# A change to a kernel

A Trainium2 kernel in raw Bass. Each change is traced through the code before it is run; then its result is given, and at the end why.

## The inputs

From the reference program:

~~~python
kernel_name = 'mk_xattn_seq_d4_seqx_r4_3a11d9'
~~~

The reference program's inputs, by name, type and shape:

~~~text
x: float32 [8, 112, 512]
ctx_1024: float32 [8, 375, 256]
pos_1xS: int32 [1, 112]
mask_BxS_ik0: int32 [8, 112]
mask_BxS2_bk0: bool [8, 375]
L0_xattn_ln_in_w: float32 [512]
L0_xattn_ln_post_attn_w: float32 [512]
L0_xattn_ln_post_cross_w: float32 [512]
L0_xattn_v_qkv: float32 [512, 1536]
L0_xattn_l_qkv: float32 [512, 1536]
L0_xattn_v_dense: float32 [512, 512]
L0_xattn_l_dense: float32 [512, 512]
L0_xattn_cq_w: float32 [512, 256]
L0_xattn_ckv_w: float32 [256, 512]
L0_xattn_cdense_w: float32 [256, 512]
L0_xattn_v_gate: float32 [512, 1376]
L0_xattn_v_up: float32 [512, 1376]
L0_xattn_v_down: float32 [1376, 512]
L0_xattn_l_gate: float32 [512, 1376]
L0_xattn_l_up: float32 [512, 1376]
L0_xattn_l_down: float32 [1376, 512]
L1_xattn_ln_q_g: float32 [512]
L1_xattn_ln_q_b: float32 [512]
L1_xattn_Wq: float32 [512, 1024]
L1_xattn_Wkv: float32 [256, 2048]
L1_xattn_Wo: float32 [1024, 512]
L1_xattn_attn_gate: float32 [1]
L1_xattn_ln_ff_g: float32 [512]
L1_xattn_ln_ff_b: float32 [512]
L1_xattn_W1: float32 [512, 2048]
L1_xattn_W2: float32 [2048, 512]
L1_xattn_ff_gate: float32 [1]
L2_xattn_W_mem: float32 [512, 256]
L2_xattn_W_gate: float32 [512, 1024]
L2_xattn_b_gate: float32 [512]
L2_xattn_norm_w: float32 [512]
L3_xattn_ln_q_g: float32 [512]
L3_xattn_ln_q_b: float32 [512]
L3_xattn_Wq: float32 [512, 1024]
L3_xattn_Wkv: float32 [256, 2048]
L3_xattn_Wo: float32 [1024, 512]
L3_xattn_attn_gate: float32 [1]
L3_xattn_ln_ff_g: float32 [512]
L3_xattn_ln_ff_b: float32 [512]
L3_xattn_W1: float32 [512, 2048]
L3_xattn_W2: float32 [2048, 512]
L3_xattn_ff_gate: float32 [1]
~~~

## The kernel

This version passes the check below. Parts that the changes do not touch are left out, as marked.

~~~python
from contextlib import ExitStack
import concourse.bass as bass
from concourse import mybir
F32 = mybir.dt.float32
F32R = mybir.dt.float32r
U8 = mybir.dt.uint8
I32 = mybir.dt.int32
ALU = mybir.AluOpType
ACT = mybir.ActivationFunctionType
AX_X = mybir.AxisListType.X
P = 128
SCRATCH = 1024
B, S, D = 8, 112, 512
T = B * S
HALF = T // 2
BPH = B // 2
KD = D // P
S2, CC, KEYS = 375, 256, 125
KC = CC // P
CH = S2 // KEYS
NH = 16
ITILES = 11
INNER = 1024
FF = 2048
BLOCKS = 8
SLOT = BLOCKS * P
RAW_RING = 3
RING = 4
# ... lines 29 to 35 stand in the diff
          ("Wq3", 4), ("Wo3", 4), ("ff3", 16)]
STORED0 = {}
N_STORED = 0
for _name, _n in STORED:
# ... lines 40 to 59 left out
def per_batch(L):
    out = []
    for b in range(2, B):
# ... lines 63 to 76 left out
USES = [u for u in WORK if u[1] not in ("q1", "q3") + MASKINGS]
# ... lines 78 to 81 left out
RING_USES = [u for u in SPLITS if u[1][:2] not in ("kv", "ct", "q1", "q3")]
# ... lines 83 to 87 left out
C_ID, C_MEAN, C_ROT, C_COS, C_SIN, C_CAUSAL, C_POS, C_EVEN, C_ODD, C_H4, C_H8, C_END = (
# ... lines 89 to 94 left out
class PoolPlan:
    def __init__(self):
        self.n = 0
        self.count = {"act": 0, "dve": 0}
        self.tiles = {}
        self.order = []
    def add(self, key, who):
        self.count[who] += 1
        self.tiles[key] = (self.n, who, self.count[who])
        self.order.append((who, self.count[who]))
# ... lines 105 to 118 stand in the diff
        self.recip = sem(name + "_recip")
        self.scaled = sem(name + "_scaled")
        self.turned = sem(name + "_turned")
        self.probs_out = sem(name + "_probs_out")
        self.summed = sem(name + "_summed")
        self.out = sem(name + "_out")
        self.k_high = sem(name + "_k_high")
        self.mask_in = [sem(f"{name}_mask_in{i}") for i in range(2)]
        self.masked = sem(name + "_masked")
def build(nc, xT, ctxF, ctxK, kmask, tt, ttT, pos, walls, vecs, gates, consts, outT):
    ctx = ExitStack()
    with ctx:
        place = [SCRATCH + 128]
        def at(name, shape, dt, offset):
            return nc.alloc_sbuf_tensor_at(name, shape, dt, offset=offset)
        def sb(name, shape, dt=F32):
            size = 1 if dt == U8 else 4
            for d in shape[1:]:
                size *= d
            offset = place[0]
            place[0] += -(-size // 32) * 32
            return at(name, shape, dt, offset)
        def sem(name):
            return ctx.enter_context(nc.semaphore(name))
        raw = sb("raw", [P, RAW_RING, SLOT])
        wh = sb("wh", [P, RING, SLOT], F32R)
        wl = sb("wl", [P, RING, SLOT], F32R)
# ... lines 146 to 154 left out
        nh_ = sb("nh", [P, KD, T], F32R)
        nl_ = sb("nl", [P, KD, T], F32R)
        ol8 = at("ol8", [P, INNER // P, T], F32R, o_f)
        fused = at("fused", [P, KD, T], F32, o_f)
        o_q = place[0]
        q1 = sb("q1", [P, INNER // P, T])
        qT = at("qT", [P, KD, T], F32, o_q)
        kT = at("kT", [P, KD, T], F32, o_q + 4 * KD * T)
        qch = at("qch", [P, KC, T], F32R, o_q)
        qcl = at("qcl", [P, KC, T], F32R, o_q + 4 * KC * T)
        kv0h = at("kv0h", [P, KC * 2 * CC], F32R, o_q + 8 * KC * T)
        kv0l = at("kv0l", [P, KC * 2 * CC], F32R, o_q + 8 * KC * T + 8 * KC * CC)
        oh8 = at("oh8", [P, INNER // P, T], F32R, o_q)
        hw = at("hw", [P, KC, T], F32, o_q)
        pc = at("pc", [P, KC, T], F32, o_q + 4 * KC * T)
        mc = at("mc", [P, KD, T], F32, o_q + 8 * KC * T)
        o_k = place[0]
        kk = sb("kk", [P, 2, 2, 376], F32R)
        v1 = sb("v1", [P, 2, CH, 2 * P])
        ctxt = at("ctxt", [P, 4, CH * CC], F32, o_k)
        place[0] = max(place[0], o_k + 4 * 4 * CH * CC)
        o_c = place[0]
        ctxh = sb("ctxh", [P, 2, KC, 376], F32R)
        ctxl = sb("ctxl", [P, 2, KC, 376], F32R)
        ctxb = at("ctxb", [P, 2, KC, 376], F32, o_c)
        mask8 = sb("mask8", [S, 2, S2], U8)
        maskf = sb("maskf", [S, 2, S2])
        vm = sb("vm", [P, B, S])
        vml = sb("vml", [P, B, S])
        vmT = sb("vmT", [S, 2, B])
        o_s = place[0]
# ... lines 186 to 197 stand in the diff
        sinT = sb("sinT", [P, S])
        gate_in = sb("gate_in", [P, 4])
        gate_t = sb("gate_t", [P, 4])
        o_p = place[0]
        pick = sb("pick", [P, S])
        onehot = at("onehot", [S, S], F32, o_p)
        nmin = sb("nmin", [S, NPROB])
        rsum = sb("rsum", [S, NPROB])
        rinv = sb("rinv", [S, NPROB])
# ... lines 207 to 217 stand in the diff
        probs = [probs_t[:, i, :] for i in range(NPROB)]
        probsT = [probsT_t[:, i, :] for i in range(NTURN)]
        psum = ctx.enter_context(nc.psum_tensor("psum", [P, 8, 512], F32))
        def pool_bank(n):
# ... lines 222 to 226 left out
        pv_bank = psum[:, 7, :]
        ident = cst[:, C_ID:C_ID + P]
        mean_w = cst[:, C_MEAN:C_MEAN + P]
        rot_w = cst[:, C_ROT:C_ROT + P]
        causal = cst[0:S, C_CAUSAL:C_CAUSAL + S]
# ... lines 232 to 262 left out
        chain = sem("chain")
# ... lines 264 to 267 left out
        sq_used = sem("sq_used")
        summed_up = sem("summed_up")
        std_used = sem("std_used")
        normed = sem("normed")
# ... lines 272 to 280 stand in the diff
        order = [(nn, half) for nn in range(5) for half in range(2)] + [
            (5, 0), (6, 0), (5, 1), (6, 1), (7, 0), (7, 1)]
        turn_of = {key: i for i, key in enumerate(order)}
        ln_turn = {key: i for i, key in enumerate([o for o in order if NORMS[o[0]][0] == "ln"])}
        split_turn = {key: i for i, key in enumerate([o for o in order if o[0] != 5])}
        def norm_done(eng, nn, half, k=KD - 1):
            eng.wait_ge(normed, turn_of[nn, half] * KD + k + 1)
        def tile_done(eng, key):
            _, who, count = plan.tiles[key]
            eng.wait_ge(emptied[who], count)
        def hcols(half):
            return slice(half * HALF, (half + 1) * HALF)
        def bcols(b):
            return slice(b * S, (b + 1) * S)
# ... lines 295 to 301 left out
        def qk_order(hooks):
            seq = []
            for group in range(2):
                for half in range(2):
                    for m in range(4 * group, 4 * group + 4):
# ... lines 307 to 383 left out
        def keys_of(i):
            return kk[:, i % 3] if i % 3 < 2 else kk2
        block = ctx.enter_context(nc.Block())
        @block.tensor
        def _(pe):
# ... lines 389 to 394 left out
            def product(out, pairs):
                for i, (lhsT, rhs) in enumerate(pairs):
                    last = nc.tensor.matmul(out, lhsT, rhs, start=(i == 0), stop=(i == len(pairs) - 1))
                return last
            def product3(out, quads):
                n = len(quads)
                for i, (ah, al, bh, bl) in enumerate(quads):
                    nc.tensor.matmul(out, ah, bh, start=(i == 0), stop=False)
                    nc.tensor.matmul(out, ah, bl, start=False, stop=False)
                    last = nc.tensor.matmul(out, al, bh, start=False, stop=(i == n - 1))
                return last
            def product3_early(out, quads, nn, half):
# ... lines 407 to 411 left out
                for i, (ah, al, bh, bl) in enumerate(quads):
                    norm_done(pe, nn, half, i)
                    last = nc.tensor.matmul(out, ah, bl, start=False, stop=(i == n - 1))
# ... lines 415 to 443 left out
            def stage(name, rhs_of, nblocks, who, mpc, ready=None, nn=None):
# ... lines 445 to 448 left out
                for j, it in enumerate(seq):
# ... lines 450 to 461 left out
                    for e in range(len(who)):
# ... lines 463 to 466 left out
                        if name in PLAIN:
                            last = product(out, [(w[:, blk[i]], rhs_of(half, i)) for i in range(nblocks)])
                        else:
                            quads = [(w[0][:, blk[i]], w[1][:, blk[i]], *rhs_of(half, i)) for i in range(nblocks)]
                            if nn is not None and first and e == 0:
                                last = product3_early(out, quads, nn, half)
                            else:
                                last = product3(out, quads)
                        last.then_inc(tile_ready, 1)
# ... lines 476 to 481 left out
            def mlp(name, nn):
                nt = HIDDEN[name]
                def down(half, i):
# ... lines 485 to 498 left out
                    for m in range(KD):
# ... lines 500 to 503 left out
                        last = nc.tensor.matmul(out, w[1][:, blk], ah, start=False, stop=(i == nt - 1))
                    last.then_inc(acc_step, 1)
# ... lines 506 to 508 left out
                for j, it in enumerate(items):
# ... lines 510 to 514 left out
                    src = [(nh_[:, k, hcols(half)], nl_[:, k, hcols(half)]) for k in range(KD)]
                    for e in range(2 if name == "mlp" else 1):
# ... lines 517 to 519 left out
                        if m == 0 and e == 0:
                            last = product3_early(pool_bank(n)[:, 0:HALF], quads, nn, half)
                        else:
                            last = product3(pool_bank(n)[:, 0:HALF], quads)
                        last.then_inc(tile_ready, 1)
# ... lines 525 to 530 left out
            def project(a, kind, i, part):
# ... lines 532 to 536 left out
                w = [t[:, 0:KC * 2 * width].rearrange("p (k n) -> p k n", k=KC) for t in both_w]
# ... lines 538 to 542 left out
                if kind == "K":
                    cols = slice(g * P, (g + 1) * P)
                    last = product3(pool_bank(n)[:, 0:376], [(w[0][:, k, cols], w[1][:, k, cols], c[0][:, k, :], c[1][:, k, :])
                                                             for k in range(KC)])
                else:
                    cols = slice(width + g * 2 * P, width + (g + 1) * 2 * P)
                    for j in ((0, 1), (2,))[part]:
                        keys = slice(j * KEYS, (j + 1) * KEYS)
                        last = product3(pool_bank(n)[0:KEYS, j % 2 * 2 * P:(j % 2 + 1) * 2 * P],
                                        [(c[0][:, k, keys], c[1][:, k, keys], w[0][:, k, cols], w[1][:, k, cols])
                                         for k in range(KC)])
                last.then_inc(tile_ready, 1)
            def scores(a, s):
                b, h = s // a.nh, s % a.nh
                out = s_bank(s)[:, 0:a.nk]
                if a is att_self:
                    ops = [(qm[:, b % 2, h // 4, h % 4, :], kT[:, h // 4, bcols(b)])]
                elif a is att_c0:
                    q = [qmx[:, b % 2, i, h // 8, h % 8, :] for i in range(2)]
                    k = [kk[:, s // 8 % 2, i, :] for i in range(2)]
                    ops = [(*q, *k)]
# ... lines 564 to 574 stand in the diff
                        pe.wait_ge(laid_out, b + 1)
                    elif a is att_2:
                        pe.wait_ge(ctx2_in[b % 2], 16 * (b // 2 + 1))
                        tile_done(pe, ("mem", 1, 1))
                    elif a is att_c0:
                        pe.wait_ge(laid_out, B + b + 1)
                if a.mask == "keys" and s % 8 == 0:
                    pe.wait_ge(split_l, SPLIT_NO[0, "q" + a.name[-1], s // 8] + 1)
                if a.k_heads and s % a.k_heads == 0:
                    tile_done(pe, (a.name, "K", s // a.k_heads, 0))
                if s >= 2:
                    pe.wait_ge(a.maxed if a.mask else a.exped, s - 1)
                if a is att_c0:
                    product3(s_bank(s)[:, 0:376], ops).then_inc(a.scored, 1)
                elif a.k_heads:
                    product(s_bank(s)[:, 0:376], ops).then_inc(a.scored, 1)
                else:
                    product(out, ops).then_inc(a.scored, 1)
            def turn(a, s):
                g = s // a.group
                pe.wait_ge(a.scaled, s + 1)
                if g >= 2 and s % a.group == 0:
                    pe.wait_ge(a.probs_out, g - 1)
                for c in range(a.chunks):
                    o = (s % a.group + c) * S
# ... lines 600 to 636 stand in the diff
                    begin_tile(("vproj", b, e), ("act", "dve")[e])
                n = plan.n - 1
                h_, l_ = chunk("v", 2 * e + k // 2)
                cols = slice((k % 2) * D, (k % 2) * D + D)
                out = pool_bank(n)[0:S, :]
                high, low = nh_[:, k, bcols(b)], nl_[:, k, bcols(b)]
                nc.tensor.matmul(out, high, h_[:, cols], start=(k == 0), stop=False)
                nc.tensor.matmul(out, high, l_[:, cols], start=False, stop=False)
                last = nc.tensor.matmul(out, low, h_[:, cols], start=False, stop=(k == KD - 1))
                if k == KD - 1:
                    last.then_inc(tile_ready, 1)
                    if b == B - 1:
# ... lines 649 to 655 stand in the diff
                            project(a, *unit)
                        if a is att_self and s % 2 == 0 and s // NH + 1 < B:
# ... lines 658 to 665 stand in the diff
            def rotate(i):
                pe.wait_ge(raw_qk, i + 1)
                n = begin_tile(("rot", i), "dve")
                nc.tensor.matmul(pool_bank(n)[:, 0:HALF], rot_w, scr[:, i % 2, :],
# ... lines 670 to 675 left out
            attention(att_self)
            stage("dense", nhl, KD, ("dve", "dve"), 1,
                  ready=lambda half, m: pe.wait_ge(att_self.out, att_self.steps // 4))
            for unit in projected(att_c0, -1):
                project(att_c0, *unit)
            stage("cq", nhl, KD, ("dve",), 2, nn=1)
            attention(att_c0)
            stage("cdense", nhl, KC, ("dve",), 4, ready=lambda half, m: pe.wait_ge(att_c0.out, att_c0.steps // 8))
            mlp("mlp", 2)
            for L, a, nq, nf in ((1, att_1, 3, 4), (3, att_3, 6, 7)):
                for unit in projected(a, -1):
                    project(a, *unit)
# ... lines 688 to 694 stand in the diff
                          ready=lambda half, m: pe.wait_ge(acc_used, mlp_out("ff1", half) + KD))
                    attention(att_2)
                    stage("memT", lambda half, i: pc[:, i, hcols(half)], KC, ("act",), 4,
                          ready=lambda half, m: pe.wait_ge(att_2.out, B))
                    stage("gate", lambda half, i: (x if i < KD else mc)[:, i % KD, hcols(half)], 8, ("act",), 1,
                          ready=lambda half, m: tile_done(pe, ("memT", 1, KD - 1)))
        @block.scalar
        def _(act):
            given = [0]
            def empty(key):
                n, who, count = plan.tiles[key]
                given[0] += 1
                assert who == "act" and count == given[0]
                act.wait_ge(tile_ready, n + 1)
                return pool_bank(n)
            def norm_part(nn, half, part):
                kind, wname, bname, e = NORMS[nn]
                if part == "s":
                    for k in range(KD):
# ... lines 714 to 716 left out
                        elif k < KD - 1:
                            act.wait_ge(centred, ln_turn[nn, half] * (KD - 1) + k + 1)
                        else:
                            tile_done(act, ("mean", nn, half))
                        if i >= 2:
                            act.wait_ge(sq_used, i - 1)
                        src = norm_src(nn)[:, k, hcols(half)] if kind == "rms" else xc[:, k, :]
                        nc.scalar.activation(sq[:, i % 2, :], src, ACT.Square).then_inc(sq_ready, 1)
# ... lines 725 to 739 left out
            def stage(name, each):
                for it in SEQ[name]:
# ... lines 742 to 747 left out
                    elif each:
                        each(it[1], it[2])
            def context(a, b):
                if a is att_2:
                    act.dma_start(ctxb[:, b % 2, :, 0:S2], ctxF[b]).then_inc(ctx2_in[b % 2], 16)
                elif a.mask == "keys":
# ... lines 754 to 756 left out
            def project(a, kind, i, part):
                if kind == "K":
# ... lines 759 to 761 left out
                    if i >= a.k_slots:
                        act.wait_ge(a.scored, a.k_heads * (i - a.k_slots + 1))
                    if a is att_c0:
                        nc.scalar.copy(kk[:, i % 2, 0, :], bank[:, 0:376]).then_inc(a.k_high, 1)
                    else:
                        for h in range(2):
                            own = slice(64 * h, 64 * h + 64)
                            last = nc.scalar.copy(keys_of(i)[own, h, :], bank[own, 0:376])
                        last.then_inc(a.k_high, 1)
# ... lines 771 to 777 stand in the diff
            def attention(a):
                for s in range(a.steps + LAG):
                    if s < a.steps:
                        act.wait_ge(a.maxed, s + 1)
                        if s >= NPROB:
                            act.wait_ge(a.turned, s - NPROB + 1)
                        src = masked_s[s % 2][:, 0:a.nk] if a.mask else s_bank(s)[:, 0:a.nk]
                        nc.scalar.activation(probs[s % NPROB][:, 0:a.nk], src, ACT.Exp, scale=-1.0,
                                             bias=nmin[:, s % NPROB:s % NPROB + 1],
                                             accum_out=rsum[:, s % NPROB:s % NPROB + 1]).then_inc(a.exped, 1)
                        for unit in projected(a, s):
                            project(a, *unit)
                        if a is att_self and s % 8 == 7 and s // NH + 1 < B:
                            values(s // NH + 1, s % NH // 8)
                        if a.mask == "keys" and s % NH == NH - 1 and s // NH + 2 < B:
                            context(a, s // NH + 2)
                        if a is att_2 and s + 2 < B:
                            context(a, s + 2)
                    t = s - LAG
                    if t >= 0 and t % a.group == a.group - 1:
# ... lines 798 to 808 stand in the diff
            for half in range(2):
                act.dma_start(x[:, :, hcols(half)], xT[:, :, hcols(half)]).then_inc(x_in[half], 16)
            act.dma_start(gate_in[:, :], gates.partition_broadcast(P)).then_inc(gate_in_s, 16)
            act.wait_ge(eps_done, 2)
# ... lines 813 to 817 left out
            def values(b, e):
# ... lines 819 to 821 left out
                if b >= 2:
                    tile_done(act, ("vproj", b - 2, 1))
# ... lines 824 to 826 left out
            attention(att_self)
            stage("dense", None)
            for unit in projected(att_c0, -1):
                project(att_c0, *unit)
# ... lines 831 to 839 left out
            def hidden(name):
                nt = HIDDEN[name]
                def high(g, src):
# ... lines 843 to 846 left out
                    nc.scalar.copy(hid_h[:, g % 2, :], src).then_inc(hid_high, 1)
                def each(half, m):
                    g = hid_no(name, half, m)
                    if name == "mlp" and m >= 1:
                        high(g - 1, scr[:, 2 + (g - 1) % 2, :])
                    bank = empty((name, half, m, 0))
                    if name == "mlp":
# ... lines 854 to 856 left out
                        if m == nt - 1:
                            high(g, scr[:, 2 + g % 2, :])
                    else:
# ... lines 860 to 862 left out
                        tile_done(act, (name, half, m, 0))
                        high(g, scr[:, g % 2, :])
                return each
            stage("mlp", hidden("mlp"))
            for L, a in ((1, att_1), (3, att_3)):
                for unit in projected(a, -1):
                    project(a, *unit)
                def wq(half, m, L=L):
                    bank = empty((f"Wq{L}", half, m))
                    nc.scalar.mul(q1[:, m, hcols(half)], bank[:, 0:HALF], -0.125).then_inc(emptied["act"], 1)
                stage(f"Wq{L}", wq)
                attention(a)
# ... lines 875 to 881 stand in the diff
                stage(f"ff{L}", hidden(f"ff{L}"))
                if L == 1:
                    def memp(half, m):
# ... lines 885 to 887 left out
                    attention(att_2)
                    act.wait_ge(att_1.masked, B)
                    for b in range(2):
                        context(att_3, b)
# ... lines 892 to 905 left out
        def _(dve):
            given = [0]
            links = [0]
            def link(ins):
                links[0] += 1
                ins.then_inc(chain, 1)
                return links[0]
# ... lines 913 to 922 left out
            def norm_part(nn, half, part):
# ... lines 924 to 926 left out
                if part == "a":
                    sum_free(nn, half, "m")
                    x_ready(dve, nn, half, 0)
                    for k in range(1, KD):
                        x_ready(dve, nn, half, k)
                        ins = nc.vector.tensor_add(total[:, :], x[:, 0, cols] if k == 1 else total[:, :], x[:, k, cols])
                        if k < KD - 1:
                            dve.wait_ge(chain, link(ins))
# ... lines 935 to 954 left out
                elif part == "f":
# ... lines 956 to 963 left out
                    for k in range(KD + 1):
                        if k < KD:
                            if kind == "rms":
                                x_ready(dve, nn, half, k)
                            src = x[:, k, cols] if kind == "rms" else xc[:, k, :]
                            nc.vector.scalar_tensor_tensor(xc[:, k, :], src, w[:, k:k + 1], rstd[:, :],
                                                           ALU.mult, ALU.mult).then_inc(nraw, 1)
                        if k >= 1:
                            j = k - 1
                            dve.wait_ge(nhigh, split_turn[nn, half] * KD + j + 1)
                            high = nh_[:, j, cols].bitcast(F32)
                            if kind == "rms":
                                ins = nc.vector.tensor_sub(nl_[:, j, cols], xc[:, j, :], high)
                            else:
                                bias = vec[:, VECS.index(bname), j:j + 1]
                                ins = nc.vector.scalar_tensor_tensor(nl_[:, j, cols], xc[:, j, :], bias, high,
                                                                     ALU.add, ALU.subtract)
                            ins.then_inc(normed, 1)
            def stage(name, each):
                for it in SEQ[name]:
                    if it[0] == "norm":
                        norm_part(*it[1:])
                    elif each and it[0] == "tile":
                        each(it[1], it[2])
            def residual(name, gate=None):
                def each(half, m):
                    bank = empty((name, half, m))
                    xs = x[:, m, hcols(half)]
                    if gate is None:
                        ins = nc.vector.tensor_add(xs, bank[:, 0:HALF], xs)
                    else:
                        ins = nc.vector.scalar_tensor_tensor(xs, bank[:, 0:HALF], gate_t[:, gate:gate + 1], xs,
                                                             ALU.mult, ALU.add)
# ... lines 997 to 1019 stand in the diff
            def project(a, kind, i, part):
                if kind == "V":
                    return
                bank = empty((a.name, kind, i, part))
                dve.wait_ge(a.k_high, i + 1)
                if a is att_c0:
                    last = nc.vector.tensor_sub(kk[:, i % 2, 1, :], bank[:, 0:376], kk[:, i % 2, 0, :].bitcast(F32))
                else:
                    for h in range(2):
                        own, other = slice(64 * h, 64 * h + 64), slice(64 - 64 * h, 128 - 64 * h)
                        last = nc.vector.tensor_sub(keys_of(i)[other, h, :], bank[own, 0:376],
                                                    keys_of(i)[own, h, :].bitcast(F32))
                last.then_inc(emptied["dve"], 1)
            def values(b, e):
                if not e:
                    return
                bank = empty(("vproj", b, 1))
                tile_done(dve, ("vproj", b, 0))
# ... lines 1038 to 1044 stand in the diff
                        nc.vector.reciprocal(rinv[:, r % NPROB:r % NPROB + 1], rsum[:, r % NPROB:r % NPROB + 1])\
                            .then_inc(a.recip, 1)
                    if s < a.steps:
                        b, h = s // a.nh, s % a.nh
                        col = nmin[:, s % NPROB:s % NPROB + 1]
                        dve.wait_ge(a.scored, s + 1)
                        if a.mask:
                            if a.mask == "keys" and h == 0:
# ... lines 1053 to 1058 left out
                            m = causal if a.mask == "causal" else maskf[:, b % 2, :]
                            nc.vector.tensor_tensor_reduce(out=masked_s[s % 2][:, 0:a.nk], in0=s_bank(s)[:, 0:a.nk],
                                                           in1=m, scale=1.0, scalar=BIG, op0=ALU.add, op1=ALU.min,
                                                           accum_out=col).then_inc(a.maxed, 1)
                        else:
# ... lines 1064 to 1070 stand in the diff
                        values(r // NH + 1, r % NH // 8)
# ... lines 1072 to 1080 stand in the diff
            nc.vector.memset(eps[:, 0:1], 1e-6).then_inc(eps_done, 1)
            nc.vector.memset(eps[:, 1:2], 1e-5).then_inc(eps_done, 1)
            posf = scr[0:S, 1, 0:S]
            wrap = scr[0:S, 2, 128:128 + S]
            dve.wait_ge(pos_in, 16)
            dve.wait_ge(cst_in, 16)
            dve.wait_ge(chain, link(nc.vector.tensor_copy(posf, scr[0:S, 3, 0:S].bitcast(I32))))
            dve.wait_ge(chain, link(nc.vector.tensor_scalar(wrap, posf, 0.0, float(S), ALU.is_lt, ALU.mult)))
            dve.wait_ge(chain, link(nc.vector.tensor_add(posf, posf, wrap)))
            dve.wait_ge(chain, link(nc.vector.tensor_scalar(wrap, posf, 0.0, float(S - 1), ALU.max, ALU.min)))
            nc.vector.tensor_scalar(onehot[:, :], wrap, cst[0:S, C_POS:C_POS + 1], None, ALU.is_equal)\
                .then_inc(onehot_done, 1)
            tti = vself[:, 0:T].bitcast(I32).rearrange("p (b s) -> p b s", b=B)
            one = vself[:, T:2 * T].rearrange("p (b s) -> p b s", b=B)
            dve.wait_ge(tt_in, 16)
            link(nc.vector.tensor_scalar(one, tti, 1.0, None, ALU.is_equal))
            link(nc.vector.memset(vm[:, :, :], 0.0))
            dve.wait_ge(chain, links[0])
            dve.wait_ge(chain, link(nc.vector.tensor_mul(vm[:, :, 0:S - 1], one[:, :, 0:S - 1], one[:, :, 1:S])))
            link(nc.vector.tensor_scalar(vml[:, :, :], vm[:, :, :], -1.0, 1.0, ALU.mult, ALU.add))
            dve.wait_ge(ttT_in, 16)
            ttf = scr[0:S, 2, 0:2 * B]
            tti2 = scr[0:S, 2, 2 * B:4 * B].bitcast(I32)
            dve.wait_ge(chain, link(nc.vector.tensor_scalar(ttf, tti2, 1.0, None, ALU.is_equal)))
            nc.vector.tensor_mul(vmT[:, 0, :], ttf[:, 0:B], ttf[:, B:2 * B]).then_inc(vmT_done, 1)
# ... lines 1106 to 1108 left out
            def part_of(name, half, m, e, scale, out):
# ... lines 1110 to 1112 left out
                dve.wait_ge(chain, n)
                dve.sem_inc(emptied["dve"], 1)
            def rope(i):
# ... lines 1116 to 1130 left out
                dve.wait_ge(chain, links[0])
# ... lines 1132 to 1149 left out
            def dense(half, m):
                xs = x[:, m, hcols(half)]
                for e in range(2):
# ... lines 1153 to 1155 left out
                    if e == 0:
                        dve.wait_ge(chain, link(ins))
# ... lines 1158 to 1171 left out
            def hidden(name, gate=None):
                nt = HIDDEN[name]
                def low(g, src):
                    dve.wait_ge(hid_high, g + 1)
                    nc.vector.tensor_sub(hid_l[:, g % 2, :], src, hid_h[:, g % 2, :].bitcast(F32)).then_inc(hid_low, 1)
                def each(half, m):
                    g = hid_no(name, half, m)
                    if name == "mlp":
# ... lines 1180 to 1183 left out
                        dve.wait_ge(chain, link(nc.vector.tensor_mul(scr[:, g % 2, :], scr[:, g % 2, :], mine)))
# ... lines 1185 to 1196 left out
                    if m == nt - 1:
                        dve.wait_ge(acc_step, g + 1)
                        for k in range(KD):
# ... lines 1200 to 1202 left out
                            else:
                                ins = nc.vector.scalar_tensor_tensor(xs, acc, gate_t[:, gate:gate + 1], xs,
# ... lines 1205 to 1209 left out
            for L, a in ((1, att_1), (3, att_3)):
# ... lines 1211 to 1216 left out
                if L == 1:
# ... lines 1218 to 1220 left out
                    def fuse(half, m):
# ... lines 1222 to 1225 left out
                        dve.wait_ge(chain, link(nc.vector.tensor_mul(t, scr[:, i % 2, :], mc[:, m, cols])))
# ... lines 1227 to 1229 left out
        def _(pool):
            def projected_all(a, b):
                return 1 + max(plan.tiles[a.name, "K", (b + 1) * NH // a.k_heads - 1, 0][0],
                               plan.tiles[a.name, "V", (b + 1) * NH // a.v_heads - 1, 1][0])
            def slot(u):
# ... lines 1235 to 1237 left out
                if name[:3] == "ctx":
# ... lines 1239 to 1241 left out
                    if c < 2 and a is att_3:
                        pool.wait_ge(att_2.scored, B)
                    if c >= 2:
                        pool.wait_ge(tile_ready, projected_all(a, c - 2))
                    src = raw[:, n % RAW_RING, 0:KC * S2].rearrange("p (k n) -> p k n", k=KC)
                    return src, ctxh[:, c % 2, :, 0:S2], ctxl[:, c % 2, :, 0:S2]
                chunk_raw = raw[:, n % RAW_RING, :]
                if name == "kv0":
                    pool.wait_ge(att_self.scored, att_self.steps)
                    return chunk_raw, kv0h[:, :], kv0l[:, :]
                if name[:2] == "kv":
                    if name == "kv1":
                        pool.wait_ge(att_c0.scored, att_c0.steps)
                    else:
                        pool.wait_ge(tile_ready, projected_all(att_1, B - 1))
                    cols = slice(c * SLOT, (c + 1) * SLOT)
# ... lines 1258 to 1262 left out
            steps = [0]
            def split_queries(u):
# ... lines 1265 to 1267 left out
                tile_done(pool, ("W" + name, b // BPH, 7))
                if i == 0:
                    norm_done(pool, {"q1": 3, "q3": 6}[name], 1)
                if i >= 2:
                    pool.wait_ge(ATT[name[-1]].scored, 8 * (i - 1))
                def step(ins):
                    steps[0] += 1
                    ins.then_inc(q_step, 1)
                    pool.wait_ge(q_step, steps[0])
                if n_split >= 1:
                    pool.wait_ge(split_l, n_split)
                for h in range(2):
                    own, other = slice(64 * h, 64 * h + 64), slice(64 - 64 * h, 128 - 64 * h)
                    src = q1[own, 4 * g:4 * g + 4, bcols(b)]
                    step(nc.gpsimd.tensor_scalar(qd[own, i % 2, h], src, 1.0, 1.0, ALU.mult, ALU.mult))
# ... lines 1283 to 1291 stand in the diff
                if name == "mself":
                    pool.wait_ge(rope_done, 8)
                    if b >= 2:
                        pool.wait_ge(att_self.scored, NH * (b - 1))
# ... lines 1296 to 1302 stand in the diff
                    work = [(qmx[:, b % 2, i, :, j, :], t[:, :, bcols(b)].bitcast(F32), C_H8 + j)
                            for j in range(8) for i, t in enumerate((qch, qcl))]
                for dst, src, col in work:
                    last = nc.gpsimd.tensor_scalar(dst, src, cst[:, col:col + 1], None, ALU.mult)
                last.then_inc(laid_out, 1)
            pool.wait_ge(cst_in, 16)
            for u in WORK:
# ... lines 1310 to 1314 left out
                if u[1] in ("q1", "q3"):
# ... lines 1316 to 1318 left out
                src, high, low = slot(u)
                nc.gpsimd.tensor_scalar(high, src, 1.0, 1.0, ALU.mult, ALU.mult).then_inc(split_h, 1)
                pool.wait_ge(split_h, n + 1)
                nc.gpsimd.tensor_tensor(low, src, high.bitcast(F32), ALU.subtract).then_inc(split_l, 1)
        @block.sync
        def _(sp):
            sp.dma_start(scr[0:S, 3, 0:S].bitcast(I32), pos.partition_broadcast(S)).then_inc(pos_in, 16)
            sp.dma_start(cst[:, :], consts).then_inc(cst_in, 16)
            sp.dma_start(vself[:, 0:T].bitcast(I32), tt.partition_broadcast(P)).then_inc(tt_in, 16)
            sp.dma_start(scr[0:S, 2, 2 * B:4 * B].bitcast(I32), ttT).then_inc(ttT_in, 16)
            for n, (use, name, c) in enumerate(USES):
                if n >= RAW_RING:
                    last = USES[n - RAW_RING]
                    if last[1] in PLAIN:
                        sp.wait_ge(*chunk_last[last])
                    else:
                        sp.wait_ge(split_l, SPLIT_NO[last] + 1)
                if name[:3] == "ctx":
                    src = ctxF[c].rearrange("p k n -> p (k n)")
                    sp.dma_start(raw[:, n % RAW_RING, 0:KC * S2], src).then_inc(raw_in[n % RAW_RING], 16)
# ... lines 1339 to 1433 left out
    after = np.concatenate([types[1:], np.zeros_like(types[:1])])
# ... lines 1435 to 1456 left out
~~~

## The check

Each version is built for the chip and then run in the instruction-level simulator with its race detector on. The run must end, and the outputs must be finite and agree with the reference within bounds. A version can fail by a data race, a semaphore race, a deadlock, NaN or inf, wrong values, a read of memory that it has not written, or a refusal by the build. The simulator fills memory that was never written with NaN and refuses most reads of bytes that still belong to an earlier tile. The race detector takes semaphore waits and drains, with what follows from them, as order. Queue order serves between TensorE's matmuls and transposes, except in the row-tile case below; on another engine it does not order a compute instruction's write after an earlier compute instruction's read, whatever the distance. It also counts as data races, when nothing orders them, two engines on one PSUM bank and 32-partition quadrant, reads included; two matmuls from different row tiles of one tiling mode into one bank and quadrant; and two Pool instructions in which different Q7 cores both read or both write the same 16 partitions, the cores being counted from each operand's start partition. A wait on an engine's compute instruction covers its earlier compute instructions. Most reads of SBUF or PSUM bytes last written under another tensor's name are refused, padding included.

## Change 1, to the kernel above

~~~diff
--- before.py
+++ after.py
@@ -29,7 +29,7 @@
 BIG = 3.4028234663852886e38
 LAG = 2
 NPROB = 3
-NTURN = 3
+NTURN = 5
 POOL = 3
 STORED = [("qk", 8), ("v", 4), ("dense", 4), ("kv0", 1), ("cq", 1), ("cdense", 1), ("gu", 22), ("down", 11),
           ("kv1", 4), ("Wq1", 4), ("Wo1", 4), ("kv3", 4), ("ff1", 16), ("mem", 1), ("memT", 1), ("gate", 4),
@@ -105,14 +105,15 @@
         self.n += 1
         return self.n - 1
 class Attention:
-    def __init__(self, name, nh, nk, group, pvgroup, mask, k_heads, v_heads, sem):
-        self.name, self.nh, self.nk, self.group, self.pvgroup, self.mask = name, nh, nk, group, pvgroup, mask
+    def __init__(self, name, nh, nk, group, outgroup, mask, k_heads, v_heads, sem):
+        self.name, self.nh, self.nk, self.group, self.outgroup, self.mask = name, nh, nk, group, outgroup, mask
         self.chunks = 1 if nk <= P else CH
         self.kw = nk // self.chunks
         self.steps = B * nh
         self.k_heads, self.v_heads = k_heads, v_heads
         self.k_slots = 3 if mask == "keys" else 2
-        self.pvlag = LAG + group + 1
+        self.quad = min(4, nh)
+        self.turn_w = max(group, self.chunks) * S
         self.scored = sem(name + "_scored")
         self.maxed = sem(name + "_maxed")
         self.exped = sem(name + "_exped")
@@ -186,12 +187,15 @@
         scr = sb("scr", [P, 4, HALF])
         xc = sb("xc", [P, KD, HALF])
         qd = at("qd", [P, 2, 2, 4, S], F32R, o_s)
-        ql = at("ql", [P, 2, 4, S], F32R, o_s + 4 * 16 * S)
-        kk2 = at("kk2", [P, 2, 376], F32R, o_s + 6 * 16 * S)
+        ql = at("ql", [P, 2, 2, 4, S], F32R, o_s + 4 * 16 * S)
+        o_n = place[0]
         sq = sb("sq", [P, 2, HALF])
         total = sb("total", [P, HALF])
         std = sb("std", [P, HALF])
         rstd = sb("rstd", [P, HALF])
+        probsT_t = at("probsT_t", [P, NTURN, 4 * S], F32, o_n)
+        assert 4 * NTURN * 4 * S <= place[0] - o_n
+        kk2 = sb("kk2", [P, 2, 376], F32R)
         cst = sb("cst", [P, C_END])
         vec = sb("vec", [P, len(VECS), KD])
         cosT = sb("cosT", [P, S])
@@ -207,11 +211,11 @@
         eps = sb("eps", [P, 2])
         o_a = place[0]
         masked_t = sb("masked_t", [S, 2, S2])
-        probs_t = sb("probs_t", [S, NPROB, S2])
-        probsT_t = sb("probsT_t", [P, NTURN, 4 * S])
+        probs_t = sb("probs_t", [S, NPROB, 376])
         hid_h = at("hid_h", [P, 2, HALF], F32R, o_a)
         hid_l = at("hid_l", [P, 2, HALF], F32R, o_a + 8 * HALF)
         vtmp = at("vtmp", [S, 2, D], F32, o_s)
+        print('PLACE', place[0])
         assert place[0] <= 229344, place[0]
         vS = vself[0:S, :].rearrange("p (b d) -> p b d", b=B)
         masked_s = [masked_t[:, i, :] for i in range(2)]
@@ -272,9 +276,9 @@
         centred = sem("centred")
         att_self = Attention("self", NH, S, 4, 4, "causal", 0, 0, sem)
         att_c0 = Attention("cross0", NH, S2, 1, 8, None, 8, 16, sem)
-        att_1 = Attention("cross1", NH, S2, 1, 2, "keys", 2, 4, sem)
+        att_1 = Attention("cross1", NH, S2, 1, 4, "keys", 2, 4, sem)
         att_2 = Attention("memory", 1, S2, 1, 1, None, 0, 0, sem)
-        att_3 = Attention("cross3", NH, S2, 1, 2, "keys", 2, 4, sem)
+        att_3 = Attention("cross3", NH, S2, 1, 4, "keys", 2, 4, sem)
         ATT = {"0": att_c0, "1": att_1, "3": att_3}
         plan = PoolPlan()
         chunk_last = {}
@@ -564,11 +568,9 @@
                 elif a is att_2:
                     ops = [(hw[:, k, bcols(b)], ctxb[:, b % 2, k, 0:S2]) for k in range(KC)]
                 else:
-                    r = slice(64 * (h % 2), 64 * (h % 2) + 64)
-                    both_q, low_q = qd[:, s // 8 % 2, h % 2, h // 2 % 4, :], ql[r, s // 8 % 2, h // 2 % 4, :]
-                    t = keys_of(s // 2)
-                    k = t[:, h % 2, :]
-                    ops = [(both_q, k), (low_q, t[r, h % 2, :])]
+                    high_q, low_q = [t[:, s // 8 % 2, h % 2, h // 2 % 4, :] for t in (qd, ql)]
+                    k = keys_of(s // 2)[:, h % 2, :]
+                    ops = [(high_q, k), (low_q, k)]
                 if h == 0:
                     if a is att_self:
                         pe.wait_ge(rope_done, 16)
@@ -600,37 +602,48 @@
                     last = nc.tensor.transpose(t_bank(g)[0:a.kw, o:o + S],
                                                probs[s % NPROB][:, c * a.kw:(c + 1) * a.kw], ident[0:S, 0:S])
                 last.then_inc(a.turned, 1)
-            def weigh(a, s):
-                b, h = s // a.nh, s % a.nh
-                g = s // a.group
-                pe.wait_ge(a.probs_out, g + 1)
-                if a is att_self and h == 0:
+            def weigh(a, u):
+                s0 = u * a.quad
+                b, h0 = s0 // a.nh, s0 % a.nh
+                p = s0 // a.outgroup
+                pe.wait_ge(a.probs_out, (u + 1) * a.quad // a.group)
+                if a is att_self and h0 == 0:
                     tile_done(pe, ("vproj", b, 1))
-                if a.v_heads and s % a.v_heads == 0:
-                    tile_done(pe, (a.name, "V", s // a.v_heads, 1))
-                if s % a.pvgroup == 0 and s >= a.pvgroup:
-                    pe.wait_ge(a.out, s // a.pvgroup)
-                pT = probsT[g % NTURN]
-                if a is att_self:
-                    last = nc.tensor.matmul(pv_bank[32 * (h % 4):32 * (h % 4) + 32, 0:S], vS[:, b, 32 * h:32 * h + 32],
-                                            pT[0:S, (h % 4) * S:(h % 4 + 1) * S], start=True, stop=True)
-                elif a is att_c0:
-                    j = h // 2
-                    o = 32 * (j % 4)
-                    for c in range(CH):
-                        last = nc.tensor.matmul(pv_bank[o:o + 32, h % 2 * S:(h % 2 + 1) * S], v1[0:KEYS, b % 2, c, 32 * j:32 * j + 32],
-                                                pT[0:KEYS, c * S:(c + 1) * S], start=(c == 0), stop=(c == CH - 1))
-                elif a is att_2:
+                if a.v_heads and s0 % a.v_heads == 0:
+                    tile_done(pe, (a.name, "V", s0 // a.v_heads, 1))
+                if s0 % a.outgroup == 0 and p >= 2:
+                    pe.wait_ge(a.out, p - 1)
+                o_pv = p % 2 * 2 * S
+                if a is att_2:
                     pe.wait_ge(ctxt_in[b % 4], 16 * (b // 4 + 1))
+                    pT = probsT[s0 % NTURN]
                     for e in range(KC):
-                        last = product(pv_bank[:, e * S:(e + 1) * S],
+                        last = product(pv_bank[:, o_pv + e * S:o_pv + (e + 1) * S],
                                        [(ctxt[0:KEYS, b % 4, c * CC + e * P:c * CC + (e + 1) * P], pT[0:KEYS, c * S:(c + 1) * S])
                                         for c in range(CH)])
-                else:
-                    o, ov = 64 * (h % 2), 64 * (h % 4)
+                    last.then_inc(a.summed, 1)
+                    return
+                if a is att_self:
+                    pT = probsT[u % NTURN]
+                    for j in range(4):
+                        h = h0 + j
+                        last = nc.tensor.matmul(pv_bank[32 * j:32 * j + 32, o_pv:o_pv + S], vS[:, b, 32 * h:32 * h + 32],
+                                                pT[0:S, j * S:(j + 1) * S], start=True, stop=True)
+                    last.then_inc(a.summed, 1)
+                    return
+                for pair in ((0, 2), (1, 3)) if a is att_c0 else ((0, 1), (2, 3)):
                     for c in range(CH):
-                        last = nc.tensor.matmul(pv_bank[o:o + 64, 0:S], v1[0:KEYS, s // 4 % 2, c, ov:ov + 64],
-                                                pT[0:KEYS, c * S:(c + 1) * S], start=(c == 0), stop=(c == CH - 1))
+                        for i in pair:
+                            h = h0 + i
+                            pT = probsT[(s0 + i) % NTURN][0:KEYS, c * S:(c + 1) * S]
+                            if a is att_c0:
+                                o, w, ov, col = 32 * (h // 2 % 4), 32, 32 * (h // 2), h % 2
+                            else:
+                                o, w, ov, col = 64 * (h % 2), 64, 64 * (h % 4), h // 2 % 2
+                            slot = s0 // a.v_heads % 2
+                            last = nc.tensor.matmul(pv_bank[o:o + w, o_pv + col * S:o_pv + (col + 1) * S],
+                                                    v1[0:KEYS, slot, c, ov:ov + w], pT,
+                                                    start=(c == 0), stop=(c == CH - 1))
                 last.then_inc(a.summed, 1)
             def values(b, e, k):
                 if k == 0:
@@ -649,7 +662,7 @@
                         for c in (2 * e, 2 * e + 1):
                             chunk_last[(0, "v", c)] = (tile_ready, plan.n)
             def attention(a):
-                for s in range(a.steps + a.pvlag):
+                for s in range(a.steps + LAG + 2):
                     if s < a.steps:
                         scores(a, s)
                         for unit in projected(a, s):
@@ -658,8 +671,9 @@
                             values(s // NH + 1, s % NH // 8, s % 8 // 2)
                     if 0 <= s - LAG < a.steps:
                         turn(a, s - LAG)
-                    if s >= a.pvlag:
-                        weigh(a, s - a.pvlag)
+                    w = s - LAG - 1
+                    if 0 <= w < a.steps and w % a.quad == a.quad - 1:
+                        weigh(a, w // a.quad)
             pe.wait_ge(cst_in, 16)
             def nhl(half, i):
                 return nh_[:, i, hcols(half)], nl_[:, i, hcols(half)]
@@ -688,7 +702,7 @@
                 stage(f"Wq{L}", nhl, KD, ("act",), 2, nn=nq)
                 attention(a)
                 stage(f"Wo{L}", lambda half, i: (oh8[:, i, hcols(half)], ol8[:, i, hcols(half)]), 8, ("dve",), 1,
-                      ready=lambda half, m, a=a: pe.wait_ge(a.out, a.steps // 2))
+                      ready=lambda half, m, a=a: pe.wait_ge(a.out, a.steps // a.outgroup))
                 mlp(f"ff{L}", nf)
                 if L == 1:
                     stage("mem", lambda half, i: x[:, i, hcols(half)], KD, ("act",), 2,
@@ -771,7 +785,7 @@
                     return
                 bank = empty((a.name, kind, i, part))
                 if i >= 2:
-                    act.wait_ge(a.summed, a.v_heads * (i - 1))
+                    act.wait_ge(a.summed, a.v_heads * (i - 1) // a.quad)
                 w = (2, 1)[part] * 2 * P
                 dst = v1[0:KEYS, i % 2, 2 * part:2 * part + (2, 1)[part], :]
                 nc.scalar.copy(dst.rearrange("p c n -> p (c n)"), bank[0:KEYS, 0:w]).then_inc(emptied["act"], 1)
@@ -798,11 +812,12 @@
                         g = t // a.group
                         act.wait_ge(a.turned, t + 1)
                         if g >= NTURN:
-                            act.wait_ge(a.summed, (g - NTURN + 1) * a.group)
+                            act.wait_ge(a.summed, (g - NTURN) * a.group // a.quad + 1)
                         w = max(a.group, a.chunks) * S
                         nc.scalar.copy(probsT[g % NTURN][0:a.kw, 0:w], t_bank(g)[0:a.kw, 0:w]).then_inc(a.probs_out, 1)
-                        if a is att_2 and NTURN <= g and g - NTURN + 4 < B:
-                            key_major(g - NTURN + 4)
+                        if a is att_2 and 3 <= g < B - 1:
+                            act.wait_ge(a.summed, g - 2)
+                            key_major(g + 1)
             def key_major(b):
                 act.dma_start(ctxt[0:KEYS, b % 4, :], ctxK[b]).then_inc(ctxt_in[b % 4], 16)
             act.dma_start(vec[:, :, :], vecs).then_inc(vec_in, 16)
@@ -875,7 +890,7 @@
                 if L == 1:
                     for b in range(2):
                         context(att_2, b)
-                    act.wait_ge(att_1.summed, att_1.steps)
+                    act.wait_ge(att_1.summed, att_1.steps // att_1.quad)
                     for b in range(4):
                         key_major(b)
                 stage(f"Wo{L}", None)
@@ -997,23 +1012,29 @@
                     ins.then_inc(emptied["dve"], 1)
                 return each
             def out_group(a, p):
-                dve.wait_ge(a.summed, (p + 1) * a.pvgroup)
-                s = p * a.pvgroup
+                dve.wait_ge(a.summed, (p + 1) * a.outgroup // a.quad)
+                s = p * a.outgroup
                 b, h = s // a.nh, s % a.nh
+                o = p % 2 * 2 * S
                 if a is att_2:
-                    nc.vector.tensor_copy(pc[:, :, bcols(b)], pv_bank[:, 0:KC * S].rearrange("p (e s) -> p e s", e=KC))\
+                    nc.vector.tensor_copy(pc[:, :, bcols(b)], pv_bank[:, o:o + KC * S].rearrange("p (e s) -> p e s", e=KC))\
                         .then_inc(a.out, 1)
                     return
-                t = h // a.pvgroup
-                src = pv_bank[:, 0:S]
+                if a.mask == "keys":
+                    src = pv_bank[:, o:o + 2 * S].rearrange("p (t s) -> p t s", t=2)
+                    high = oh8[:, h // 2:h // 2 + 2, bcols(b)]
+                    dve.wait_ge(chain, link(nc.vector.tensor_copy(high, src)))
+                    nc.vector.tensor_sub(ol8[:, h // 2:h // 2 + 2, bcols(b)], src, high.bitcast(F32)).then_inc(a.out, 1)
+                    return
+                t = h // a.outgroup
+                src = pv_bank[:, o:o + S]
                 if a is att_c0:
                     src = pick[:, :]
-                    dve.wait_ge(chain, link(nc.vector.tensor_scalar(src, pv_bank[:, 0:S], cst[:, C_EVEN:C_EVEN + 1], None,
+                    dve.wait_ge(chain, link(nc.vector.tensor_scalar(src, pv_bank[:, o:o + S], cst[:, C_EVEN:C_EVEN + 1], None,
                                                                     ALU.mult)))
-                    dve.wait_ge(chain, link(nc.vector.scalar_tensor_tensor(src, pv_bank[:, S:2 * S], cst[:, C_ODD:C_ODD + 1],
+                    dve.wait_ge(chain, link(nc.vector.scalar_tensor_tensor(src, pv_bank[:, o + S:o + 2 * S], cst[:, C_ODD:C_ODD + 1],
                                                                            src, ALU.mult, ALU.add)))
-                high = (nh_ if a in (att_self, att_c0) else oh8)[:, t, bcols(b)]
-                low = (nl_ if a in (att_self, att_c0) else ol8)[:, t, bcols(b)]
+                high, low = nh_[:, t, bcols(b)], nl_[:, t, bcols(b)]
                 n = link(nc.vector.tensor_copy(high, src))
                 dve.wait_ge(chain, n)
                 nc.vector.tensor_sub(low, src, high.bitcast(F32)).then_inc(a.out, 1)
@@ -1038,7 +1059,10 @@
                 nc.vector.scalar_tensor_tensor(vS[:, b, :], bank[0:S, :], vmT[:, 1, b:b + 1], vtmp[:, b % 2, :],
                                                ALU.mult, ALU.add).then_inc(emptied["dve"], 1)
             def attention(a):
-                for s in range(a.steps + a.pvlag):
+                if a.nk == S2:
+                    dve.wait_ge(chain, link(nc.vector.memset(probs_t[:, :, S2:S2 + 1], 0.0)))
+                wide = a.nk + a.nk % 2
+                for s in range(a.steps + LAG + 2):
                     r = s - 1
                     if 0 <= r < a.steps:
                         dve.wait_ge(a.exped, r + 1)
@@ -1064,7 +1088,7 @@
                             nc.vector.tensor_reduce(col, s_bank(s)[:, 0:a.nk], AX_X, ALU.min).then_inc(a.maxed, 1)
                     if 0 <= r < a.steps:
                         dve.wait_ge(a.recip, r + 1)
-                        pr = probs[r % NPROB][:, 0:a.nk]
+                        pr = probs[r % NPROB][:, 0:wide]
                         nc.vector.tensor_scalar(pr, pr, rinv[:, r % NPROB:r % NPROB + 1], None, ALU.mult)\
                             .then_inc(a.scaled, 1)
                     if a is att_self and 0 <= r < a.steps and r % 8 == 7 and r // NH + 1 < B:
@@ -1072,9 +1096,9 @@
                     if 0 <= r < a.steps:
                         for unit in projected(a, r):
                             project(a, *unit)
-                    w = s - a.pvlag
-                    if w >= 0 and w % a.pvgroup == a.pvgroup - 1:
-                        out_group(a, w // a.pvgroup)
+                    w = s - LAG - 2
+                    if 0 <= w < a.steps and w % a.outgroup == a.outgroup - 1:
+                        out_group(a, w // a.outgroup)
             for t in (ctxh, ctxl):
                 for b in range(2):
                     nc.vector.memset(t[:, b, :, S2:S2 + 1].bitcast(F32), 0.0).then_inc(pad_done, 1)
@@ -1283,9 +1307,10 @@
                     step(nc.gpsimd.tensor_scalar(qd[other, i % 2, h], src, 1.0, 1.0, ALU.mult, ALU.mult))
                 nc.gpsimd.sem_inc(split_h, 1)
                 for h in range(2):
-                    own = slice(64 * h, 64 * h + 64)
-                    step(nc.gpsimd.tensor_tensor(ql[own, i % 2], q1[own, 4 * g:4 * g + 4, bcols(b)],
-                                                 qd[own, i % 2, h].bitcast(F32), ALU.subtract))
+                    own, other = slice(64 * h, 64 * h + 64), slice(64 - 64 * h, 128 - 64 * h)
+                    src, high = q1[own, 4 * g:4 * g + 4, bcols(b)], qd[own, i % 2, h].bitcast(F32)
+                    step(nc.gpsimd.tensor_tensor(ql[own, i % 2, h], src, high, ALU.subtract))
+                    step(nc.gpsimd.tensor_tensor(ql[other, i % 2, h], src, high, ALU.subtract))
                 nc.gpsimd.sem_inc(split_l, 1)
             def lay_out(u):
                 _, name, b = u
@@ -1296,7 +1321,7 @@
                     work = [(qm[:, b % 2, :, j, :], qT[:, :, bcols(b)], C_H4 + j) for j in range(4)]
                 else:
                     if b == 0:
-                        pool.wait_ge(att_self.summed, att_self.steps)
+                        pool.wait_ge(att_self.summed, att_self.steps // att_self.quad)
                     tile_done(pool, ("cq", b // BPH, 1))
                     if b >= 2:
                         pool.wait_ge(att_c0.scored, NH * (b - 1))
~~~

### Trace

**1. The hunks in order.**
- `NTURN` goes 3 to 5.
- `pvgroup` becomes `outgroup`, `pvlag` goes, and `quad=min(4,nh)` arrives.
- `ql` gets a second `h` axis. `probsT_t` moves onto `sq/total/std/rstd`, and `kk2` gets its own space.
- `probs_t` widens to 376.
- `att_1` and `att_3` use outgroup 4.
- `scores` uses full 128-row `ql`.
- `weigh` runs once per quad and alternates column halves of `pv_bank` (bank 7).
- The PE loop lag changes.
- Waits on `out` and `summed` are rescaled, as is the ACT reuse of `probsT`. `key_major` gets a wait.
- `out_group` reads alternating halves.
- DVE memsets the pad of `probs_t`.
- Pool writes `ql` in both partition halves, and its `att_self.summed` wait is rescaled.

**2. Layout.** HALF=448, S=112.
- `qd` is 2·2·4·112·4 = 7168 bytes, and `o_s+64*S` is o_s+7168. `ql` is another 7168. `scr` plus `xc` is 7168+7168 = 14336, so `ql` ends exactly at `o_n`.
- `probsT_t` takes 5·448·4 = 8960. `sq` 3584 + 3·1792 = 8960, so the assert holds.
- Removed from the tail: 5376. Added: `kk2` 3008 and about 12 for `probs_t`. The total shrinks.
- `hid_h` and `hid_l` take 7168 from `o_a`. `masked_t` 3008 + `probs_t` 4512 = 7520 covers them. Space closes.

**3. Pad of `probs_t`.** `tensor_scalar` now touches column 375. The memset of `probs_t[:, :, S2:S2+1]`, waited on through `chain`, writes it under the same name before each 375-key attention. The exp writes 0:375 only. At `att_1` the pad of slots 0 and 1 lies over `hid_l`, last read by PE; DVE has waited `acc_step` for the final down products. This closes.

**4. Low queries.** `qd` holds the high part in both halves. `keys_of` holds high keys in `own` and low keys in `other`. `ql` now holds the low part in both halves, so (high+low)q·(high+low)k results. Both halves are written for each h, each write followed by `pool.wait_ge(q_step, steps[0])`. Reuse of slot i%2 is guarded by `scored >= 8*(i-1)`. Operands start at partition 0 or 64. This closes.

**5. `probsT` reuse.** Self: at g=5 ACT waits `summed >= (5-5)*4//4+1 = 1`, the weigh that read slot 0. Cross: g=5 waits 1 (quad 0, steps 0-3) and g=9 waits 2, which covers step 4, the previous user of slot 4. Memory: quad=1, so g=5 waits 1. Is there a deadlock? Cross `weigh(0)` runs at PE s=6 and needs `probs_out` 4, given at ACT s=5. ACT first waits on `summed` at s=7. No cycle. `weigh(1)` at PE s=10 needs 8, given at ACT s=9; the wait for 2 is at ACT s=11. Fine.

**6. V slot reuse.** The wait for i=2 is `v_heads*1//quad`. For `att_1` this is 1, needing `probs_out` 4. The old wait of `summed` 4 needed the same. The schedule in `projected` is left out, but the dependency on `probs_out` is no later than before.

**7. Accumulation flags.** In its first quad, cross0 pair (0,2) uses quadrants j=0 and 1, column 0; pair (1,3) uses the same quadrants, column 1, after the first pair has finished. `att_1` pair (0,1) uses partitions 0-63 and 64-127. Open groups are always in different quadrants, and the Trainium skill's PSUM page limits the bit clearing to the written quadrants. A later `start` clears bits, not data. This closes.

**8. Bank 7 between PE and DVE.** The halves differ in columns, but both lie in one bank. The PSUM page says that disjoint columns of one bank and quadrant still collide. The explicit wait is only `if s0 % a.outgroup == 0 and p >= 2: pe.wait_ge(a.out, p - 1)`, so groups 0..p-2 are done. What orders `out_group(p-1)` before the writes of group p?

Self, and likewise `att_1/3`: `out_group(0)` is at DVE s=7 (w=s-4=3), after `scaled` 7. `scaled` 8 follows at s=8. PE `weigh(1)` is at s=10, after `turn(8)`, which waits `scaled >= 9`. A wait on a DVE instruction covers its earlier ones, so this is ordered. At the tail, `weigh(31)` at s=130 follows `turn(127)`, waiting 128 from DVE s=128; `out_group(30)` was at DVE s=127. Ordered.

Cross0: `out_group(0)` is at DVE s=11. The first quad of group 1 is `weigh(2)` at PE s=14, after `turn(12)` waiting `scaled` 13, from DVE s=13. Ordered.

**9. Same question for `att_2`.** Here nh=1, quad=1, outgroup=1, steps=8. `weigh(1)` is at PE s=4 (w=s-3=1), p=1, and takes no `out` wait. `out_group(0)` is at DVE s=4 (w=s-4=0), after the `scaled` of r=3 (value 4).

Waits on PE before `weigh(1)`:
- `scores(4)` waits `exped >= 3`.
- `turn(2)` waits `scaled >= 3`, from DVE s=3, one iteration before `out_group(0)`.
- `probs_out >= 2` comes from ACT s=3, which has waited `maxed >= 4`, given at DVE s=3.
- `ctx2_in[0]` for b=4 was issued by ACT at s=2, and `ctxt_in[1]` was loaded before the attention.

None reaches DVE s=4's `out_group(0)`.

The other direction: `out_group(0)` waits `summed >= 1`, satisfied by `weigh(0)`. DVE s=4 also waited `scored >= 5`, from `scores(4)`, which PE issues before `weigh(1)`, and `exped >= 4`. Nothing makes DVE wait for `weigh(1)`.

So PE writes `pv_bank[:, 224:448]` while DVE may read `pv_bank[:, 0:224]`: same bank, all four quadrants, no order.

**10. Is it a one-off?** Middle trip u=4: p=4 waits `out >= 3`, which is groups 0..2. `out_group(3)` is at DVE s=7; `turn(5)` waits `scaled` 6 from DVE s=6. Unordered. Last, u=7: the wait is `out >= 6`, and `out_group(6)` is at DVE s=10 while the final `scaled` 8 came at s=8. Unordered. The replaced code waited `out >= s`, every earlier group.

**11. Remaining waits.** `key_major(g+1)` for g=3 waits `summed >= 1`, so `ctxt` slot 0 is free. `Wo` waits 128//4 = 32 outs, and 32 groups exist. Pool's `att_self.summed` 32 equals 32 weighs. These close. Whether left-out norm parts touch the `probsT_t` region early cannot be settled from the printed lines.

**12. Weighing.** Self, cross0 and cross1 are protected by the DVE lag. The memory attention, with one step per group, has too short a lag and an `out` wait loosened by one group. The missing edge does not depend on timing, and the check counts same-bank, same-quadrant access by two engines as a race. No deadlock, space or value fault was found ahead of it. The forecast is a PSUM bank race in `att_2`.

Verdict before the run: it fails with a data race (chance of passing: 6 in 100).

### Result

The version failed with a data race.

~~~text
PsumBankConflict: PSUM bank conflict (core 0): DVE READ(psum) and the earlier PE WRITE(psum) both use PSUM bank 7, partitions 0-31, and nothing orders them: the earlier instruction is PE instruction #7439 and engine DVE is only synchronized with PE instructions through #7430.
Prior Instruction I-10015 :  PE Matmult out=[dt.float32@psum_set+3920:[[4096, 128], [1, 112]]] in=[dt.float32@probsT_t_92_set+672:[[2240, 125], [1, 112]], dt.float32@ctxt_75_set+1408:[[3072, 125], [1, 128]]] start_tensor_calc=False stop_tensor_calc=True tile_size=(128, 128) tile_position=(0, 0)  update:S[memory_summed]++1
Current Instruction I-24050 : DVE TensorCopy wait:S[memory_summed]>=1 out=[dt.float32@pc_71_set:[[1792, 128], [896, 2], [1, 112]]] in=[dt.float32@psum_set+3584:[[4096, 128], [1, 224]]]  update:S[memory_out]++1
~~~

## Trying a fix

Step 9 found it: PE #7439 writes group 1 from psum column 3920 (336 within bank 7) while the `memory` TensorCopy reads group 0 from 3584; `memory_summed` >= 1 reaches only #7430. A repair can make `weigh` wait for every earlier group's `a.out`.

~~~diff
--- before.py
+++ after.py
@@ -612,6 +612,6 @@
                 if a.v_heads and s0 % a.v_heads == 0:
                     tile_done(pe, (a.name, "V", s0 // a.v_heads, 1))
-                if s0 % a.outgroup == 0 and p >= 2:
-                    pe.wait_ge(a.out, p - 1)
+                if s0 % a.outgroup == 0 and p >= 1:
+                    pe.wait_ge(a.out, p)
                 o_pv = p % 2 * 2 * S
                 if a is att_2:
~~~

Group p now starts after `out_group(p - 1)`, so no PE write meets a DVE read in bank 7. In `att_2`, DVE trip 4 needs `scored` 5 and `summed` 1, both issued before `weigh(1)`, so no cycle appears; the other attentions already had this order through `scaled`. Space is unchanged. The main remaining risk is a hidden fault in the rest of `att_2` or in `att_3`, whose twin `att_1` ran before the reported race. Chance of passing: 88 in 100.

The patched version passed the check.

The pass confirms `pe.wait_ge(a.out, p)` as a cure; the patched version was not run on a chip. Only `att_2` lacked the order. It gives up overlapping a group's matmuls with the previous copy there, and makes alternating halves needless. The try misreads one wait: "`memory_summed` >= 1 reaches only #7430". `weigh(0)` meets that wait; #7430 ends `scores(4)`, which DVE reaches through `dve.wait_ge(a.scored, s + 1)`.

## Why change 1 failed

The deciding rule is that two engines on one bank and quadrant conflict even on disjoint columns. It comes from the stated check and the Trainium skill's PSUM page. Before the change, `pe.wait_ge(a.out, s // a.pvgroup)` held each group until all earlier copies were done. A chip is exposed too: that page reports `PSUM_COLLISION` and mostly wrong data when such accesses overlap; whether these would is not run.

The trace in hindsight. The forecast was right. Step 9 decided it, naming the very pair in the message; step 10's later trips recount correctly but are not run. One number in step 2 is false: "about 12 for `probs_t`". The raw size goes from 4500 to 4512 bytes, but `sb` rounds 4500 up to 4512 already, so placement grows by 0 and the tail shrinks by 5376-3008 = 2368. Step 6 leans on the left-out `projected`, and step 11 left early use of the `probsT_t` region open. The patched version keeps that layout and those waits and passes, which settles both for the check. Step 8's lag arithmetic for self, cross0 and cross1 recounts correctly; the message names no pair there.

To carry over. When a PSUM accumulator is double-buffered by columns inside one bank and its release wait is loosened by one group, check for every caller, above all the one with the fewest steps per group, that another wait still orders the next matmul after the previous group's read.
